# A change to a kernel

A Trainium2 kernel in raw Bass. Each change is traced through the code before it is run; then its result is given, and at the end why.

## The inputs

From the reference program:

~~~python
kernel_name = 'mk_prb_d2_jaxref_r8_318fe0'
~~~

The reference program's inputs, by name, type and shape:

~~~text
L0_attn_x: float32 [8, 256, 128]
L0_attn_gamma: float32 [1, 1, 128]
L0_attn_beta: float32 [1, 1, 128]
L0_attn_w_qkv: float32 [128, 384]
L0_attn_w_out: float32 [128, 128]
L0_attn_b_out: float32 [128]
L0_ffn_norm_scale: float32 [128]
L0_ffn_w_router: float32 [8, 128]
L0_ffn_w_up: float32 [8, 512, 128]
L0_ffn_w_down: float32 [8, 128, 256]
L1_attn_gamma: float32 [128]
L1_attn_w_q: float32 [128, 1024]
L1_attn_w_kv: float32 [128, 2048]
L1_attn_null_kv: float32 [16, 4, 64]
L1_attn_q_scale: float32 [64]
L1_attn_k_scale: float32 [64]
L1_attn_w_out: float32 [1024, 128]
L1_ffn_gate_w: float32 [8, 128]
L1_ffn_w13_weight: float32 [8, 512, 128]
L1_ffn_w2_weight: float32 [8, 128, 256]
~~~

## The kernel

This version passes the check below. Parts that the changes do not touch are left out, as marked.

~~~python
from contextlib import ExitStack
import numpy as np
import concourse.bass as bass
from concourse import mybir
F32 = mybir.dt.float32
F32R = mybir.dt.float32r
U32 = mybir.dt.uint32
ALU = mybir.AluOpType
ACT = mybir.ActivationFunctionType
AX = mybir.AxisListType
P = 128
B, S, D = 8, 256, 128
T = S // P
E = 8
HID = 256
HB = HID // P
H0, DH0 = 4, 32
H1, DH1 = 16, 64
# ... lines 19 to 24 stand in the diff
HALF = 8
# ... lines 26 to 31 stand in the diff
    return [float(np.float32(start * start ** i)) for i in range(H1)]
class Progress:
    def __init__(self, sem, names):
        self.sem, self.names, self.per = sem, list(names), len(names)
        self.index = {n: i + 1 for i, n in enumerate(self.names)}
        self.next = 0
    def __call__(self, name):
        assert self.names[self.next % self.per] == name, (name, self.names[self.next % self.per])
        self.next += 1
        return self.sem, 1
    def at(self, b, name):
        if isinstance(b, int):
            b = min(b, B - 1)
        return self.sem, b * self.per + (2 * self.per + self.index[name])
# ... lines 46 to 56 left out
def build(nc, x, w_small, w_up0, w_dn0, w_qkv1, w_out1, w_up1, w_dn1, null_k, null_v, consts, distance, out):
    ctx = ExitStack()
    with ctx:
        def sb(name, shape, dt=F32):
            return ctx.enter_context(nc.sbuf_tensor(name, shape, dt))
        def bank(name):
            return ctx.enter_context(nc.psum_tensor(name, [P, 512], F32))
        def sem(name):
            return ctx.enter_context(nc.semaphore(name))
        def progress(name, names):
            return Progress(sem(name), names)
        small = sb("small", [P, SMALL_COLS])
        cst = sb("cst", [P, CONST_COLS])
        up_h = [sb(f"up_h{i}", [P, E, 2 * HID], F32R) for i in range(2)]
        up_l = [sb(f"up_l{i}", [P, E, 2 * HID], F32R) for i in range(2)]
# ... lines 72 to 89 stand in the diff
        wout0, router0, router1 = (cols(small, SMALL, n) for n in ("wout0", "router0", "router1"))
        gamma0, beta0, rms_scale, gamma1 = (cols(small, SMALL, n) for n in ("gamma0", "beta0", "rms", "gamma1"))
        qs2, ks2 = (cols(small, SMALL, n) for n in ("qs2", "ks2"))
        b_out = cols(small, SMALL, "b_out")[0:1]
        ones_row = cols(cst, CONST, "ones")[0:1]
        x_in = sb("x_in", [P, T, D])
# ... lines 96 to 125 left out
        topi = [sb(f"topi{i}", [P, T, E], U32) for i in range(2)]
        topf = [sb(f"topf{i}", [P, T, 2]) for i in range(2)]
        tw = [sb(f"tw{i}", [P, 8, T]) for i in range(2)]
        one = [sb(f"one{i}", [P, 2, T, E]) for i in range(2)]
        cw = [sb(f"cw{i}", [P, T, E]) for i in range(2)]
        qk = sb("qk", [P, 2, T, HD1])
# ... lines 132 to 159 stand in the diff
        b_prT, b_pv, b_front = bank("b_prT"), bank("b_pv"), bank("b_front")
        def proj_bank(b, n):
            return turn_banks[n % 3] if isinstance(b, int) and b == 0 else b_front
        turn_banks = [b_front, *b_sim]
        small_in, const_in, up0_in, dn0_in = (sem(n) for n in ("small_in", "const_in", "up0_in", "dn0_in"))
        qkv_in, wout_in, up1_in, dn1_in, null_in, dist_in = (sem(n) for n in ("qkv_in", "wout_in", "up1_in", "dn1_in", "null_in", "dist_in"))
        half_set = sem("half_set")
        pad_set = sem("pad_set")
        bias_set = sem("bias_set")
# ... lines 169 to 174 stand in the diff
        PROJ = [f"proj{n}" for n in range(8)]
        VS = [f"v{n}" for n in range(4)]
        SS = lambda n: [f"ss{n}", f"floor{n}"]
        LN = lambda r: [f"stats{r}", f"aggr{r}", f"var{r}"]
        TOP = lambda r: [f"{n}{r}" for n in ("max", "idx", "idxf")]
        pe_f0 = progress("pe_f0", ["T0", "qk0", "vk0", "ctx", "mix", "out0"])
        act_f0 = progress("act_f0", ["xaT", "xfT", "kexp", "vk", "mix", "xfh", "topexp"])
        pool_f0 = progress("pool_f0", ["rstd0", "rstd1", "xfl"])
# ... lines 183 to 186 left out
        act_f1 = progress("act_f1", ["xaT1", "xfT1", "rexp0", "rexp1"] + [x for n in range(8) for x in (f"proj{n}", f"sq{n}")] + QKT + VS + ["xfh1"])
        pool_f1 = progress("pool_f1", ["rstd2", "rstd3", "start1"] + [x for n in range(8) for x in (f"rn{n}", f"nrm{n}")] + ["xfl1"])
# ... lines 189 to 194 left out
        dve_moe = [progress(f"dve_moe{i}", moe_order(i, ["ga", "hid"], ["y"])) for i in range(2)]
        def expert_before(b, layer, e):
            if e:
                return layer, b, e - 1
            return (0, b + 1, E - 1) if layer else (1, b - 2, E - 1)
        def head_order(per_step):
# ... lines 201 to 231 stand in the diff
                    if h and piece % 2 == 0:
                        scores(b, p, m0, m1)
                    if h and piece % 2:
                        values(b, p, m0, m1)
# ... lines 236 to 242 left out
        def nothing(*_):
            pass
        def all_rounds(engine, parts):
            in_round(-1, *parts, m1=False, h=False)
            with engine.Fori(0, B - 2) as b:
                in_round(b, *parts)
            in_round(B - 2, *parts, f0=False)
            in_round(B - 1, *parts, m0=False, f0=False, f1=False)
        block = ctx.enter_context(nc.Block())
        @block.sync
        def _(sp):
            sp.sem_inc(x_loaded, 16)
            sp.sem_inc(out_stored, 16)
            def load_x(b):
                sp.wait_ge(*dve_f0.at(b - 1, "start0"))
                sp.dma_start(x_in[:], x[b].rearrange("(t p) d -> p t d", p=P)).then_inc(x_loaded, 16)
            def store(b):
                sp.wait_ge(*dve_heads.at(b, f"add{STEPS // 4 - 1}"))
                sp.wait_ge(*dve_moe[1].at(b, f"y{E - 1}"))
                sp.dma_start(out[b].rearrange("(t p) d -> p t d", p=P), acc1[:]).then_inc(out_stored, 16)
            load_x(0)
            sp.dma_start(cst[:], consts).then_inc(const_in, 16)
            sp.dma_start(small[:], w_small).then_inc(small_in, 16)
            sp.dma_start(raw_up[0], w_up0).then_inc(up0_in, 16)
# ... lines 267 to 273 stand in the diff
            sp.dma_start(down[1][:].rearrange("p e a c -> p (e a c)"), w_dn1).then_inc(dn1_in, 16)
            load_x(1)
            with sp.Fori(0, B - 2) as b:
                load_x(b + 2)
                store(b)
            store(B - 2)
            store(B - 1)
# ... lines 281 to 296 stand in the diff
                if k == 18:
                    pool.wait_ge(*act_f0.at(b, "xfh"))
                    pool.wait_ge(*pe_moe[0].at(b - 1, f"u{E - 1}"))
                    nc.gpsimd.tensor_tensor(xf_l[0][:], xfT[:], xf_h[0][:].bitcast(F32), ALU.subtract)\
                        .then_inc(*pool_f0("xfl"))
            def front1(b, k):
                if k in (17, 18):
                    r = k - 15
                    pool.wait_ge(*dve_f1.at(b, f"var{r}"))
                    nc.gpsimd.tensor_tensor(rstd[r][:, 0:T], var[r][:, 0:T], halves[:, 0:T], ALU.pow)\
                        .then_inc(*pool_f1(f"rstd{r}"))
                if k == 24:
                    pool.wait_ge(*dve_moe[0].at(b, f"y{E - 1}"))
                    pool.wait_ge(*dve_moe[1].at(b - 1, "y0"))
                    pool.wait_ge(*dve_heads.at(b - 1, "add0"))
                    pool.sem_inc(pool_met, 1)
                    nc.gpsimd.tensor_copy(start1[:], acc0[:]).then_inc(*pool_f1("start1"))
                def piece_of(n):
                    return n // 4, n // 2 % 2, n % 2
                if 26 <= k < 34:
# ... lines 317 to 320 left out
                    nc.gpsimd.tensor_tensor(rn[:, w, t, hs], ss[:, w, t, hs], halves[:, 0:HALF], ALU.pow).then_inc(*pool_f1(f"rn{n}"))
                    part = qk[:, w, t, g * 512:g * 512 + 512].rearrange("p (h d) -> p h d", h=HALF)
                    pool.wait_ge(*pool_f1.at(b, f"rn{n}"))
                    nc.gpsimd.tensor_tensor(part, part, rn[:, w, t, hs].unsqueeze(2).to_broadcast([P, HALF, DH1]), ALU.mult)\
                        .then_inc(*pool_f1(f"nrm{n}"))
                if k == PIECES - 1:
                    pool.wait_ge(*act_f1.at(b, "xfh1"))
# ... lines 328 to 350 stand in the diff
                    nc.scalar.activation(xaT[:], b_front[:, 0:S], ACT.Identity, bias=beta0, scale=gamma0)\
                        .then_inc(*act_f0("xaT"))
                    act.wait_ge(*pool_f1.at(b - 2, "xfl1"))
                    nc.scalar.activation(xfT[:], b_front[:, S:2 * S], ACT.Copy, scale=rms_scale).then_inc(*act_f0("xfT"))
# ... lines 355 to 358 left out
                if k == 10:
                    act.wait_ge(*pe_f0.at(b, "vk0"))
                    nc.scalar.activation(vk[:].rearrange("p a t d -> p (a t d)"), b_front[:], ACT.Copy).then_inc(*act_f0("vk"))
                if k == 13:
                    act.wait_ge(*pe_f0.at(b, "mix"))
                    nc.scalar.activation(mix[:], b_front[:, 0:D], ACT.Copy).then_inc(*act_f0("mix"))
                if k == 36:
                    act.wait_ge(*dve_f0.at(b, "gap"))
                    nc.scalar.activation(tw[0][:, 1], tw[0][:, 0], ACT.Exp).then_inc(*act_f0("topexp"))
                if k == 17:
                    act.wait_ge(*pe_moe[0].at(b - 1, f"u{E - 1}"))
                    act.wait_ge(*act_f0.at(b, "xfT"))
                    nc.scalar.activation(xf_h[0][:], xfT[:], ACT.Copy).then_inc(*act_f0("xfh"))
            def front1(b, k):
                if k == 21:
                    act.wait_ge(*pe_f0.at(b + 1, "out0"))
                    act.wait_ge(*pool_f0.at(b + 1, "xfl"))
                    act.wait_ge(*pe_f1.at(b, "T1"))
                    nc.scalar.activation(xaT[:], b_front[:, 0:S], ACT.Copy, scale=gamma1).then_inc(*act_f1("xaT1"))
                    nc.scalar.activation(xfT[:], b_front[:, S:2 * S], ACT.Copy).then_inc(*act_f1("xfT1"))
                if k == 23:
                    act.wait_ge(*dve_f1.at(b, "nrmax"))
                    for t in range(T):
                        nc.scalar.activation(prob[:, t], rt[1][:, t], ACT.Exp, bias=tw[1][:, 0, t:t + 1],
                                             accum_out=tw[1][:, 1, t:t + 1]).then_inc(*act_f1(f"rexp{t}"))
                if 24 <= k < 32:
                    n = k - 24
                    act.wait_ge(*pe_f1.at(b, f"proj{n}"))
                    if n == 0:
                        act.wait_ge(up_lo[1], 1)
                        act.wait_ge(*pe_f1.at(b - 1, "qkT7"))
                    part = qk[:, n // 4, n // 2 % 2, n % 2 * 512:n % 2 * 512 + 512]
                    nc.scalar.activation(part, proj_bank(b, n)[:], ACT.Copy).then_inc(*act_f1(f"proj{n}"))
                    act.wait_ge(*act_f1.at(b, f"proj{n}"))
                    act.wait_ge(*(dve_f1.at(b, f"ss{n - 1}") if n else dve_f1.at(b - 1, "ss7")))
                    nc.scalar.activation(sq[:], part, ACT.Square).then_inc(*act_f1(f"sq{n}"))
                if 31 <= k < 39:
                    n = k - 31
                    w, t, g = n // 4, n // 2 % 2, n % 2
                    act.wait_ge(*pe_f1.at(b, f"qkT{n}"))
                    if n == 0:
# ... lines 400 to 412 stand in the diff
                if k == PIECES - 1:
                    act.wait_ge(*act_f1.at(b, "xfT1"))
                    act.wait_ge(*pe_moe[1].at(b - 1, f"u{E - 1}"))
                    nc.scalar.activation(xf_h[1][:], xfT[:], ACT.Copy).then_inc(*act_f1("xfh1"))
            def hidden(b, p, m0, m1):
                for layer, e in experts_at(p, m0, m1):
                    act.wait_ge(*pe_moe[layer].at(b + 1 - layer, f"g{e}"))
                    if e < 2:
                        l1, b1, e1 = expert_before(b + 1 - layer, layer, 0)
                        act.wait_ge(*dve_moe[l1].at(b1, f"hid{E - 2 + e}"))
                    else:
                        act.wait_ge(*dve_moe[layer].at(b + 1 - layer, f"hid{e - 2}"))
# ... lines 425 to 436 stand in the diff
                                             bias=mneg[:, qt, h:h + 1], accum_out=lsum[:, qt, h:h + 1])\
                            .then_inc(*act_heads(f"exp{ab}{p}"))
                for half in halves_at(p, 8):
                    act.wait_ge(*pe_heads.at(b, f"oT{half}"))
                    nc.scalar.activation(oT[:].rearrange("p a q -> p (a q)"), b_y[:], ACT.Copy)\
                        .then_inc(*act_heads(f"oT{half}"))
            def values(b, p, m0, m1):
                if 1 <= p <= STEPS:
                    p1 = p - 1
                    n1 = P * (p1 // HP + 1)
                    act.wait_ge(*pe_heads.at(b, f"prT{p1}"))
                    if p1 >= 3:
                        act.wait_ge(*pe_heads.at(b, f"pv{p1 - 3}"))
                    nc.scalar.activation(prT[p1 % 3][:, :, 0:n1], b_prT[:, 0:2 * n1].rearrange("p (a n) -> p a n", a=2),
                                         ACT.Copy).then_inc(*act_heads(f"prT{p1}"))
            def split_up0(parts):
                act.wait_ge(up0_in, 16)
                for c in parts:
                    nc.scalar.activation(quarter(up_h[0], c), quarter(raw_up[0], c), ACT.Copy).then_inc(up_hi[0], 1)
            def biases(heads):
                act.wait_ge(dist_in, 16)
                for h in heads:
                    nc.scalar.activation(bias[:, h], dist, ACT.Copy, scale=slopes()[h]).then_inc(bias_set, 1)
# ... lines 460 to 467 left out
            for k in range(13, 18):
                front0(0, k)
            act.wait_ge(up1_in, 16)
            nc.scalar.activation(up_h[1][:].rearrange("p e n -> p (e n)"), raw_up[1], ACT.Copy).then_inc(up_hi[1], 1)
# ... lines 472 to 477 stand in the diff
            for prog in (dve_f0, dve_f1, *dve_moe, dve_heads):
                dve.sem_inc(prog.sem, 2 * prog.per)
            nc.vector.memset(gpad[:], -1.0).then_inc(pad_set, 1)
            def layer_norm_stats(b, f, r, src, eps=LN_EPS):
# ... lines 482 to 485 left out
                dve.sem_inc(dve_met, 1)
# ... lines 487 to 490 left out
                nc.vector.tensor_scalar(var[r][:, 0:T], mv[r][:, :, 1], eps, None, ALU.add).then_inc(*f(f"var{r}"))
# ... lines 492 to 496 left out
            def top2_max(b, f, i, src):
# ... lines 498 to 501 left out
                dve.sem_inc(dve_met, 1)
# ... lines 503 to 508 left out
            def combine(b, f, i, w):
# ... lines 510 to 515 left out
                nc.vector.tensor_tensor(cw[i][:], one[i][:, 0], one[i][:, 1], ALU.add).then_inc(*f(f"cw{i}"))
            def front0(b, k):
                if k == 0:
                    dve.wait_ge(x_loaded, b * 16 + 32)
                    layer_norm_stats(b, dve_f0, 0, x_in)
                if k == 1:
                    dve.wait_ge(*pool_f0.at(b, "rstd0"))
# ... lines 523 to 528 stand in the diff
                    nc.vector.scalar_tensor_tensor(out=var[1][:, T:2 * T], in0=var[1][:, T:2 * T], scalar=RMS_EPS,
                                                   in1=mv[1][:, :, 1], op0=ALU.add, op1=ALU.add).then_inc(*dve_f0("ms"))
                if k == 3:
# ... lines 532 to 537 stand in the diff
                    dve.wait_ge(*dve_moe[0].at(b - 1, "y0"))
                    nc.vector.scalar_tensor_tensor(out=start0[:], in0=xn[:], scalar=2.0, in1=x_in[:], op0=ALU.mult, op1=ALU.add)\
                        .then_inc(*dve_f0("start0"))
                if k == 7:
# ... lines 542 to 544 left out
                if k == 9:
                    dve.wait_ge(*act_f0.at(b, "kexp"))
                    nc.vector.reciprocal(ksum[:, 1:2], ksum[:, 0:1]).then_inc(*dve_f0("rksum"))
# ... lines 548 to 550 left out
                if k == 12:
                    dve.wait_ge(const_in, 16)
                    dve.wait_ge(*pe_f0.at(b, "ctx"))
                    nc.vector.tensor_tensor(ctxT[:], b_front[:, 0:P], head_mask, ALU.mult).then_inc(*dve_f0("ctxT"))
                if k == 16:
                    dve.wait_ge(*dve_f0.at(b, "start0"))
                    dve.wait_ge(*pe_f0.at(b, "out0"))
                    nc.vector.tensor_tensor(start0[:].rearrange("p t d -> p (t d)"), b_front[:, 0:S],
                                            start0[:].rearrange("p t d -> p (t d)"), ALU.add).then_inc(*dve_f0("out0"))
# ... lines 560 to 582 left out
            def front1(b, k):
# ... lines 584 to 600 left out
                if 25 <= k < 33:
                    n = k - 25
                    dve.wait_ge(*act_f1.at(b, f"sq{n}"))
                    part = ss[:, n // 4, n // 2 % 2, n % 2 * 8:n % 2 * 8 + 8]
# ... lines 605 to 673 left out
            def expert_out(b, layer, e, m0):
                f, acc, start = dve_moe[layer], (acc0, acc1)[layer], (start0, start1)[layer]
                dve.wait_ge(*pe_moe[layer].at(b, f"dn{e}"))
                if e == 0 and layer == 0:
                    dve.wait_ge(*dve_f0.at(b, "cw0"))
                    dve.wait_ge(*pool_f1.at(b - 1, "start1"))
                if e == 0 and layer == 1:
                    dve.wait_ge(*dve_f1.at(b, "cw1"))
                    dve.wait_ge(*pool_f1.at(b, "start1"))
# ... lines 683 to 690 left out
            def outputs(b, p, m0, m1):
                for layer, e in experts_at(p - 1, m0, m1):
                    expert_out(b + 1 - layer, layer, e, m0)
            def hidden(b, p, m0, m1):
                for layer, e in experts_at(p, m0, m1):
# ... lines 696 to 725 stand in the diff
                    dve.wait_ge(*pe_heads.at(b, f"op{half}"))
                    begin = half == 0 and not (isinstance(b, int) and b == B - 1)
                    if begin:
                        dve.wait_ge(*pool_f1.at(b, "start1"))
                        dve.wait_ge(out_stored, b * 16 + 16)
                    nc.vector.tensor_tensor(acc1[:, half // 2], b_y[:, 0:D], (start1 if begin else acc1)[:, half // 2], ALU.add)\
                        .then_inc(*dve_heads(f"add{half}"))
                    dve.wait_ge(*dve_heads.at(b, f"add{half}"))
                for half in halves_at(p, 5):
# ... lines 735 to 750 stand in the diff
                    dve.wait_ge(*dve_heads.at(b, f"rl{half}"))
                    dve.wait_ge(*pe_heads.at(b, f"pvn{half}"))
                    nc.vector.tensor_tensor(o[:].rearrange("p (h d) -> p h d", h=HALF),
                                            b_pv[:].rearrange("p (h d) -> p h d", h=HALF),
                                            rl[:, q, h0:h0 + HALF].unsqueeze(2).to_broadcast([P, HALF, DH1]), ALU.mult)\
                        .then_inc(*dve_heads(f"o{half}"))
            def split_up0(parts):
                for c in parts:
                    dve.wait_ge(up_hi[0], c + 1)
                    nc.vector.tensor_tensor(quarter(up_l[0], c), quarter(raw_up[0], c), quarter(up_h[0], c).bitcast(F32), ALU.subtract)\
                        .then_inc(up_lo[0], 1)
            for k in range(8):
                front0(0, k)
# ... lines 764 to 770 stand in the diff
            dve.wait_ge(null_dve, 2)
            nc.vector.tensor_scalar(nk_ss[:, 0:2], nk_ss[:, 0:2], 1e-24, None, ALU.max).then_inc(null_dve, 1)
            split_up0((1, 2))
            for k in range(10, 13):
# ... lines 775 to 781 stand in the diff
            nc.vector.tensor_scalar(qscale[:], qscale[:], -SIM_SCALE, None, ALU.mult).then_inc(qscale_set, 1)
# ... lines 783 to 793 stand in the diff
            for prog in (pe_f0, pe_f1, *pe_moe, pe_heads):
                pe.sem_inc(prog.sem, 2 * prog.per)
            def matmul3(ps, w_h, w_l, x_h, x_l, start=True):
                nc.tensor.matmul(ps, w_h, x_h, start=start, stop=False, skip_group_check=True)
                nc.tensor.matmul(ps, w_h, x_l, start=False, stop=False, skip_group_check=True)
                return nc.tensor.matmul(ps, w_l, x_h, start=False, stop=True, skip_group_check=True)
            def turn_inputs(b, f, r):
                pe.wait_ge(const_in, 16)
                pe.wait_ge(*f.at(b, f"tin{r}"))
                for i in range(2 * T):
# ... lines 804 to 810 stand in the diff
                    pe.wait_ge(small_in, 16)
                    pe.wait_ge(*act_f0.at(b, "xfT"))
                    nc.tensor.matmul(b_front[:, 0:S], wq0, xaT[:], start=True, stop=True)
                    nc.tensor.matmul(b_front[:, S:2 * S], wk0, xaT[:], start=True, stop=True).then_inc(*pe_f0("qk0"))
# ... lines 815 to 826 left out
                if k == 13:
                    pe.wait_ge(*dve_f0.at(b, "ctxT"))
                    nc.tensor.matmul(b_front[:, 0:D], ctxT[:], wout0, start=True, stop=True).then_inc(*pe_f0("mix"))
# ... lines 830 to 846 left out
            def front1(b, k):
# ... lines 848 to 862 left out
                if 31 <= k < 39:
# ... lines 864 to 867 left out
                    for i in range(4):
                        hp = 4 * g + i
# ... lines 870 to 887 left out
            def shared_bank_free(b, steps):
                for p in steps:
                    for half in halves_at(p, 5):
                        pe.wait_ge(*dve_heads.at(b, f"pnT{half}"))
                    for half in halves_at(p, 8):
                        pe.wait_ge(*act_heads.at(b, f"oT{half}"))
                    for half in halves_at(p, 9):
                        pe.wait_ge(*dve_heads.at(b, f"add{half}"))
# ... lines 896 to 911 left out
            def hidden(b, p, m0, m1):
                for layer, e in experts_at(p, m0, m1):
                    expert_up(b + 1 - layer, layer, e)
            def scores(b, p, m0, m1):
                qt = p // HP
# ... lines 917 to 951 stand in the diff
                        ins = nc.tensor.transpose(b_y[:, i * P:(i + 1) * P], o[:, i * P:(i + 1) * P], ident)
                    ins.then_inc(*pe_heads(f"oT{half}"))
                for half in halves_at(p, 9):
                    pe.wait_ge(wout_in, 16)
                    pe.wait_ge(*act_heads.at(b, f"oT{half}"))
                    for i in range(4):
                        ins = nc.tensor.matmul(b_y[:, 0:D], oT[:, i], wout1[:, half % 2 * 4 + i], start=(i == 0), stop=(i == 3))
                    ins.then_inc(*pe_heads(f"op{half}"))
            def values(b, p, m0, m1):
                if 1 <= p <= STEPS:
# ... lines 962 to 972 stand in the diff
                    q3 = p3 // HP
                    if p3 % 4 == 0:
                        pe.wait_ge(*(dve_heads.at(b, f"o{p3 // 4 - 1}") if p3 else dve_heads.at(b - 1, f"o{STEPS // 4 - 1}")))
                    if p3 == 0:
                        pe.wait_ge(*act_f1.at(b, "v3"))
                    pe.wait_ge(*act_heads.at(b, f"prT{p3}"))
# ... lines 979 to 984 left out
                    ins.then_inc(*pe_heads(f"pv{p3}"))
                for half in halves_at(p, 6):
                    pe.wait_ge(*dve_heads.at(b, f"pnT{half}"))
                    nc.tensor.matmul(b_pv[:], pnT[:], nvbd[:, half % 2], start=False, stop=True, skip_group_check=True)\
                        .then_inc(*pe_heads(f"pvn{half}"))
            for k in range(PIECES):
                front0(0, k)
            pe.wait_ge(null_dve, 4)
# ... lines 993 to 995 left out
def table(widths):
    out, at = {}, 0
    for name, n in widths:
        out[name] = (at, n)
        at += n
# ... lines 1001 to 1007 stand in the diff
        at, n = CONST[name]
        c[:, at:at + n] = a
# ... lines 1010 to 1023 stand in the diff
    import concourse.bacc as _bacc
    from concourse import mybir as _mybir
    from concourse.bass_utils import run_bass_kernel_spmd as _run
    a = {k: _np.asarray(v) for k, v in inputs.items()}
# ... lines 1028 to 1037 left out
    null = a["L1_attn_null_kv"].reshape(H1, NULL, 2, DH1)
    null_k = null[:, :, 0].reshape(H1 * NULL, DH1)
    null_v = _np.zeros((HALF, NULL, T, HALF, DH1), null.dtype)
# ... lines 1041 to 1063 left out
~~~

## The check

Each version is built for the chip and then run in the instruction-level simulator with its race detector on. The run must end, and the outputs must be finite and agree with the reference within bounds. A version can fail by a data race, a semaphore race, a deadlock, NaN or inf, wrong values, a read of memory that it has not written, or a refusal by the build. The simulator fills memory that was never written with NaN and refuses most reads of bytes that still belong to an earlier tile.

## Change 1, to the kernel above

~~~diff
--- before.py
+++ after.py
@@ -19,6 +19,7 @@
 HD1 = H1 * DH1
 HP = H1 // 2
 NULL = 2
+KEYS = NULL + S
 SIM_SCALE = 8.0
 GROUPS = 4
 LN_EPS, RMS_EPS = 1e-5, 1e-6
@@ -26,6 +27,8 @@
 STEPS = T * HP
 ROUND = STEPS + 6
 PIECES = 2 * ROUND
+NULL_PARTS = (0, 32, 64)
+NULL_ROWS = 96
 FAR = 1e38
 def slopes():
     start = 2.0 ** (-2.0 ** (-(np.log2(H1) - 3.0)))
@@ -72,18 +75,16 @@
         down = [sb(f"down{i}", [P, E, HB, D]) for i in range(2)]
         qkv1 = sb("qkv1", [P, 3 * HD1])
         wout1 = sb("wout1", [P, HP, D])
-        bias = sb("bias", [P, H1, S])
+        bias = sb("bias", [P, H1, KEYS])
         nkw = sb("nkw", [NULL * H1, 2, DH1])
         nk_ss = sb("nk_ss", [NULL * H1, 4])
-        nkbd = sb("nkbd", [P, HP, 2 * NULL])
-        nvbd = sb("nvbd", [NULL * HALF, T, HALF * DH1])
+        nvbd = sb("nvbd", [NULL_ROWS, T, HALF * DH1], F32R)
         qscale = sb("qscale", [P, 1])
         halves = sb("halves", [P, 64])
         def cols(tile, table, name):
             at, n = table[name]
             return tile[:, at:at + n]
         ident = cols(cst, CONST, "ident")
-        null_bias = cols(cst, CONST, "null_bias").rearrange("p (t n) -> p t n", t=T)
         head_mask = cols(cst, CONST, "head_mask")
         iota8 = cols(cst, CONST, "iota8")
         wq0, wk0, wv0 = (cols(small, SMALL, n) for n in ("wq0", "wk0", "wv0"))
@@ -132,28 +133,28 @@
         sq = sb("sq", [P, HD1 // 2])
         ss = sb("ss", [P, 2, T, H1])
         rn = sb("rn", [P, 2, T, H1])
-        qkT = sb("qkT", [P, 2, HP, S])
+        qkT = sb("qkT", [P, HP * (S + KEYS)])
+        qT = qkT[:, 0:HP * S].rearrange("p (h n) -> p h n", h=HP)
+        kT = qkT[:, HP * S:].rearrange("p (h n) -> p h n", h=HP)
         v = sb("v", [P, T, HD1])
         th = [sb(f"th{i}", [P, HB * S]) for i in range(2)]
         hid = [sb(f"hid{i}", [P, HB, S]) for i in range(2)]
-        sn = sb("sn", [P, T, H1, NULL])
-        nmin = sb("nmin", [P, T, H1])
         mneg = sb("mneg", [P, T, H1])
         lsum = sb("lsum", [P, T, H1])
         rl = sb("rl", [P, T, H1])
-        prb = [sb(f"prb{i}", [P, 2, S]) for i in range(2)]
+        prb = [sb(f"prb{i}", [P, 2, KEYS]) for i in range(2)]
         prT = [sb(f"prT{i}", [P, 2, S]) for i in range(3)]
-        pnd = sb("pnd", [P, HALF, NULL])
-        pn = sb("pn", [P, HALF, NULL])
-        pnT = sb("pnT", [NULL * HALF, P])
+        pn3 = sb("pn3", [P, NULL_ROWS], F32R)
+        pnT = sb("pnT", [NULL_ROWS, P], F32R)
         o = sb("o", [P, HALF * DH1])
         oT = sb("oT", [P, 4, P])
-        raw_up = [qkT[:].rearrange("p a b c -> p (a b c)"), qk[:].rearrange("p a b c -> p (a b c)")]
+        raw_up = [qkT[:, 0:E * 2 * HID], qk[:].rearrange("p a b c -> p (a b c)")]
         dist = prb[0][:, 0]
         def quarter(t, c):
             flat = t if len(t.shape) == 2 else t[:].rearrange("p e n -> p (e n)")
             n = E * 2 * HID // 4
             return flat[:, c * n:(c + 1) * n]
+        raw_nv = v[0:NULL_ROWS].rearrange("p t (a n) -> p (t a) n", a=2)[:, 0:T]
         nk_sq = prT[0][0:NULL * H1, 0, 0:2 * DH1].rearrange("p (a d) -> p a d", a=2)
         b_gate, b_up, b_y = bank("b_gate"), bank("b_up"), bank("b_y")
         b_sim = [bank("b_simA"), bank("b_simB")]
@@ -169,6 +170,7 @@
         qscale_set = sem("qscale_set")
         up_hi, up_lo = [sem(f"up_hi{i}") for i in range(2)], [sem(f"up_lo{i}") for i in range(2)]
         null_dve, null_pool, null_pe = sem("null_dve"), sem("null_pool"), sem("null_pe")
+        nv_in, nv_zero, nv_high, nv_set = (sem(n) for n in ("nv_in", "nv_zero", "nv_high", "nv_set"))
         x_loaded, out_stored = sem("x_loaded"), sem("out_stored")
         dve_met, pool_met = sem("dve_met"), sem("pool_met")
         QKT = [f"qkT{n}" for n in range(8)]
@@ -201,31 +203,29 @@
             return [n for p in range(ROUND) for n in per_step(p)]
         def halves_at(p, late):
             return [(p - late) // 4] if p >= late and (p - late) % 4 == 0 and (p - late) // 4 < STEPS // 4 else []
-        def pair_order(p):
-            return ((1, "B"), (0, "A")) if p % HP == 0 else ((0, "A"), (1, "B"))
         def pe_head_steps(p):
             out = []
             if p < STEPS:
-                out += [f"null{p // HP}"] * (p % HP == 0) + [f"sim{ab}{p}" for _, ab in pair_order(p)]
+                out += [f"simA{p}", f"simB{p}"]
             out += [f"pnT{h}" for h in halves_at(p, 5)] + [f"oT{h}" for h in halves_at(p, 8)] + [f"op{h}" for h in halves_at(p, 9)]
             out += [f"prT{p - 1}"] * (1 <= p <= STEPS)
             out += [f"pv{p - 3}"] * (3 <= p < STEPS + 3)
             return out + [f"pvn{h}" for h in halves_at(p, 6)]
         def dve_head_steps(p):
-            out = [f"pnd{h}" for h in halves_at(p, 4)]
+            out = []
             if p < STEPS:
-                out += [f"sn{p // HP}", f"nmin{p // HP}"] * (p % HP == 0) + [f"sim{ab}{p}" for _, ab in pair_order(p)]
+                out += [f"simA{p}", f"simB{p}"]
             out += [f"add{h}" for h in halves_at(p, 9)]
-            out += [n for h in halves_at(p, 5) for n in (f"pnT{h}", f"l1_{h}", f"l2_{h}", f"rl{h}")]
+            out += [n for h in halves_at(p, 5) for n in (f"pnT{h}", f"rl{h}")]
             return out + [f"o{h}" for h in halves_at(p, 6)]
         def act_head_steps(p):
-            out = [f"pn{h}" for h in halves_at(p, 4)]
-            out += [f"exp{ab}{p}" for _, ab in pair_order(p)] if p < STEPS else []
+            out = [f"exp{ab}{p}" for ab in "AB"] if p < STEPS else []
             out += [f"oT{h}" for h in halves_at(p, 8)]
             return out + [f"prT{p - 1}"] * (1 <= p <= STEPS)
         pe_heads = progress("pe_heads", head_order(pe_head_steps))
         dve_heads = progress("dve_heads", head_order(dve_head_steps))
         act_heads = progress("act_heads", head_order(act_head_steps))
+        pool_heads = progress("pool_heads", [f"{n}{p}" for p in range(STEPS) for n in ("pnh", "pnl")])
         def in_round(b, scores, values, outputs, hidden, front0, front1, m0=True, m1=True, f0=True, f1=True, h=True):
             for p in range(ROUND):
                 for piece in (2 * p, 2 * p + 1):
@@ -267,7 +267,8 @@
             sp.dma_start(down[0][:].rearrange("p e a c -> p (e a c)"), w_dn0).then_inc(dn0_in, 16)
             sp.dma_start(dist, distance).then_inc(dist_in, 16)
             sp.dma_start(nkw[:].rearrange("p a d -> p (a d)"), null_k).then_inc(null_in, 16)
-            sp.dma_start(nvbd[:].rearrange("p a d -> p (a d)"), null_v).then_inc(null_in, 16)
+            for row in NULL_PARTS:
+                sp.dma_start(raw_nv[row:row + NULL * HALF].rearrange("p a d -> p (a d)"), null_v).then_inc(nv_in, 16)
             sp.dma_start(raw_up[1], w_up1).then_inc(up1_in, 16)
             sp.dma_start(qkv1[:], w_qkv1).then_inc(qkv_in, 16)
             sp.dma_start(wout1[:].rearrange("p h c -> p (h c)"), w_out1).then_inc(wout_in, 16)
@@ -281,16 +282,18 @@
             sp.wait_ge(out_stored, 16 * (B + 1))
         @block.gpsimd
         def _(pool):
-            for prog in (pool_f0, pool_f1):
+            for prog in (pool_f0, pool_f1, pool_heads):
                 pool.sem_inc(prog.sem, 2 * prog.per)
             nc.gpsimd.memset(halves[:], -0.5).then_inc(half_set, 1)
+            nc.gpsimd.memset(nvbd[:].bitcast(F32), 0.0).then_inc(nv_zero, 1)
+            nc.gpsimd.memset(pn3[:].bitcast(F32), 0.0).then_inc(nv_zero, 1)
             def front0(b, k):
                 if k == 0:
                     pool.wait_ge(half_set, 1)
                     pool.wait_ge(*dve_f0.at(b, "var0"))
                     nc.gpsimd.tensor_tensor(rstd[0][:, 0:T], var[0][:, 0:T], halves[:, 0:T], ALU.pow)\
                         .then_inc(*pool_f0("rstd0"))
-                if k == 1:
+                if k == 2:
                     pool.wait_ge(*dve_f0.at(b, "ms"))
                     nc.gpsimd.tensor_tensor(rstd[1][:], var[1][:], halves[:, 0:2 * T], ALU.pow)\
                         .then_inc(*pool_f0("rstd1"))
@@ -328,23 +331,45 @@
                     pool.wait_ge(*pe_moe[1].at(b - 1, f"u{E - 1}"))
                     nc.gpsimd.tensor_tensor(xf_l[1][:], xfT[:], xf_h[1][:].bitcast(F32), ALU.subtract)\
                         .then_inc(*pool_f1("xfl1"))
-            for k in range(2):
+            def scores(b, p, m0, m1):
+                if p < STEPS:
+                    if p >= 4 and p % 4 == 0:
+                        pool.wait_ge(*pe_heads.at(b, f"pnT{p // 4 - 1}"))
+                    if p == 0:
+                        pool.wait_ge(nv_zero, 2)
+                        pool.wait_ge(*pe_heads.at(b - 1, f"pnT{STEPS // 4 - 1}"))
+                    pool.wait_ge(*act_heads.at(b, f"expB{p}"))
+                    pool.sem_inc(pool_met, 1)
+                    at = p % 4 * 2 * NULL
+                    null = prb[p % 2][:, :, 0:NULL]
+                    part = pn3[:].rearrange("p (g c) -> p g c", c=32)[:, :, at:at + 2 * NULL].rearrange("p g (i j) -> p g i j", i=2)
+                    for g in (0, 2):
+                        ins = nc.gpsimd.tensor_copy(part[:, g], null)
+                    ins.then_inc(*pool_heads(f"pnh{p}"))
+                    pool.wait_ge(*pool_heads.at(b, f"pnh{p}"))
+                    nc.gpsimd.tensor_tensor(part[:, 1], null, part[:, 0].bitcast(F32), ALU.subtract).then_inc(*pool_heads(f"pnl{p}"))
+            for k in range(3):
                 front0(0, k)
             pool.wait_ge(null_dve, 3)
             nc.gpsimd.tensor_tensor(nk_ss[:, 2:4], nk_ss[:, 0:2], halves[0:NULL * H1, 0:2], ALU.pow).then_inc(null_pool, 1)
-            for k in range(2, PIECES):
+            for k in range(3, PIECES):
                 front0(0, k)
             pool.wait_ge(up_hi[1], 1)
             nc.gpsimd.tensor_tensor(up_l[1][:].rearrange("p e n -> p (e n)"), raw_up[1],
                                     up_h[1][:].rearrange("p e n -> p (e n)").bitcast(F32), ALU.subtract)\
                 .then_inc(up_lo[1], 1)
-            all_rounds(pool, (nothing, nothing, nothing, nothing, front0, front1))
+            pool.wait_ge(nv_high, 3)
+            pool.wait_ge(up_lo[1], 1)
+            low = slice(NULL_PARTS[2], NULL_PARTS[2] + NULL * HALF)
+            nc.gpsimd.tensor_tensor(nvbd[low], raw_nv[low], nvbd[low].bitcast(F32), ALU.subtract).then_inc(nv_set, 1)
+            pool.wait_ge(nv_set, 1)
+            all_rounds(pool, (scores, nothing, nothing, nothing, front0, front1))
         @block.scalar
         def _(act):
             for prog in (act_f0, act_f1, *act_moe, act_heads):
                 act.sem_inc(prog.sem, 2 * prog.per)
             def front0(b, k):
-                if k == 5:
+                if k == 6:
                     act.wait_ge(small_in, 16)
                     act.wait_ge(*pe_f1.at(b - 2, "v3"))
                     act.wait_ge(*pe_f0.at(b, "T0"))
@@ -400,13 +425,15 @@
                         act.wait_ge(qscale_set, 2)
                         act.wait_ge(up_lo[0], 4)
                         act.wait_ge(*pe_heads.at(b - 1, f"simB{STEPS - 1}"))
-                    nc.scalar.activation(qkT[:, w, 4 * g:4 * g + 4, t * P:(t + 1) * P],
+                    dst = kT[:, 4 * g:4 * g + 4, NULL + t * P:NULL + (t + 1) * P] if w else qT[:, 4 * g:4 * g + 4, t * P:(t + 1) * P]
+                    nc.scalar.activation(dst,
                                          turn_banks[n % 3][:].rearrange("p (h q) -> p h q", h=4), ACT.Copy,
                                          **({} if w else {"scale": qscale[:]})).then_inc(*act_f1(f"qkT{n}"))
                 if 38 <= k < 42:
                     n = k - 38
                     act.wait_ge(*pe_f1.at(b, f"v{n}"))
                     if n == 0:
+                        act.wait_ge(nv_set, 1)
                         act.wait_ge(*pe_heads.at(b - 1, f"pv{STEPS - 1}"))
                     nc.scalar.activation(v[:, n // 2, n % 2 * 512:n % 2 * 512 + 512], turn_banks[(8 + n) % 3][:], ACT.Copy)\
                         .then_inc(*act_f1(f"v{n}"))
@@ -425,12 +452,9 @@
                     nc.scalar.activation(th[e % 2][:], b_gate[:], ACT.Tanh, scale=0.5).then_inc(*act_moe[layer](f"th{e}"))
             def scores(b, p, m0, m1):
                 qt = p // HP
-                n = P * (qt + 1)
-                for half in halves_at(p, 4):
-                    act.wait_ge(*dve_heads.at(b, f"pnd{half}"))
-                    nc.scalar.activation(pn[:], pnd[:], ACT.Exp).then_inc(*act_heads(f"pn{half}"))
+                n = NULL + P * (qt + 1)
                 if p < STEPS:
-                    for i, ab in pair_order(p):
+                    for i, ab in enumerate("AB"):
                         h = 2 * (p % HP) + i
                         act.wait_ge(*dve_heads.at(b, f"sim{ab}{p}"))
                         nc.scalar.activation(prb[p % 2][:, i, 0:n], prb[p % 2][:, i, 0:n], ACT.Exp, scale=-1.0,
@@ -472,6 +496,11 @@
             for k in range(18, PIECES):
                 front0(0, k)
             biases(range(6, H1))
+            act.wait_ge(nv_in, 48)
+            act.wait_ge(nv_zero, 1)
+            for row in NULL_PARTS:
+                rows = slice(row, row + NULL * HALF)
+                nc.scalar.activation(nvbd[rows], raw_nv[rows], ACT.Copy).then_inc(nv_high, 1)
             all_rounds(act, (scores, values, nothing, hidden, front0, front1))
         @block.vector
         def _(dve):
@@ -523,6 +552,7 @@
                     normalise(xn, x_in, 0).then_inc(*dve_f0("xn0"))
                     dve.wait_ge(*dve_f0.at(b, "xn0"))
                     layer_norm_stats(b, dve_f0, 1, xn)
+                if k == 2:
                     nc.vector.tensor_tensor(var[1][:, T:2 * T], mv[1][:, :, 0], mv[1][:, :, 0], ALU.mult)\
                         .then_inc(*dve_f0("msq"))
                     dve.wait_ge(*dve_f0.at(b, "msq"))
@@ -532,6 +562,7 @@
                     dve.wait_ge(*pool_f0.at(b, "rstd1"))
                     dve.wait_ge(*pe_f1.at(b - 2, "T1"))
                     normalise(tin, xn, 1)
+                if k == 4:
                     for t in range(T):
                         ins = nc.vector.tensor_scalar(tin[:, T + t], xn[:, t], rstd[1][:, T + t:T + t + 1], None, ALU.mult)
                     ins.then_inc(*dve_f0("tin0"))
@@ -696,30 +727,19 @@
                     expert(b + 1 - layer, layer, e)
             def scores(b, p, m0, m1):
                 qt = p // HP
-                n = P * (qt + 1)
-                for half in halves_at(p, 4):
-                    q, h0 = half // 2, half % 2 * HALF
-                    dve.wait_ge(*dve_heads.at(b, f"simB{4 * half + 3}"))
-                    nc.vector.tensor_tensor(pnd[:], mneg[:, q, h0:h0 + HALF].unsqueeze(2).to_broadcast([P, HALF, NULL]),
-                                            sn[:, q, h0:h0 + HALF], ALU.subtract).then_inc(*dve_heads(f"pnd{half}"))
+                n = NULL + P * (qt + 1)
                 if p < STEPS:
-                    if p % HP == 0:
+                    if p == 0:
                         dve.wait_ge(bias_set, H1)
-                        dve.wait_ge(*pe_heads.at(b, f"null{qt}"))
-                        nc.vector.tensor_tensor(sn[:, qt].rearrange("p h j -> p (h j)"), b_sim[0][:, 0:NULL * H1], null_bias[:, qt],
-                                                ALU.add).then_inc(*dve_heads(f"sn{qt}"))
-                        dve.wait_ge(*dve_heads.at(b, f"sn{qt}"))
-                        nc.vector.tensor_tensor(nmin[:, qt], sn[:, qt, :, 0], sn[:, qt, :, 1], ALU.min)\
-                            .then_inc(*dve_heads(f"nmin{qt}"))
-                        dve.wait_ge(*dve_heads.at(b, f"nmin{qt}"))
-                    for i, ab in pair_order(p):
+                    for i, ab in enumerate("AB"):
                         h = 2 * (p % HP) + i
                         if p >= 2:
                             dve.wait_ge(*pe_heads.at(b, f"prT{p - 2}"))
+                            dve.wait_ge(*pool_heads.at(b, f"pnl{p - 2}"))
                         dve.wait_ge(*pe_heads.at(b, f"sim{ab}{p}"))
                         dve.sem_inc(dve_met, 1)
                         nc.vector.tensor_tensor_reduce(prb[p % 2][:, i, 0:n], b_sim[i][:, 0:n],
-                                                       bias[:, h, S - n:S], 1.0, nmin[:, qt, h:h + 1],
+                                                       bias[:, h, KEYS - n:KEYS], 1.0, float(np.finfo(np.float32).max),
                                                        ALU.add, ALU.min, mneg[:, qt, h:h + 1])\
                             .then_inc(*dve_heads(f"sim{ab}{p}"))
                 for half in halves_at(p, 9):
@@ -735,16 +755,10 @@
                     for before in halves_at(p, 9):
                         dve.wait_ge(*pe_heads.at(b, f"op{before}"))
                     dve.wait_ge(*pe_heads.at(b, f"pnT{half}"))
-                    nc.vector.tensor_copy(pnT[:], b_y[0:NULL * HALF, D:D + P]).then_inc(*dve_heads(f"pnT{half}"))
+                    nc.vector.tensor_copy(pnT[:], b_y[0:NULL_ROWS, D:D + P]).then_inc(*dve_heads(f"pnT{half}"))
                     q, h0 = half // 2, half % 2 * HALF
-                    dve.wait_ge(*act_heads.at(b, f"pn{half}"))
-                    nc.vector.tensor_tensor(rl[:, q, h0:h0 + HALF], pn[:, :, 0], pn[:, :, 1], ALU.add)\
-                        .then_inc(*dve_heads(f"l1_{half}"))
-                    dve.wait_ge(*dve_heads.at(b, f"l1_{half}"))
-                    nc.vector.tensor_tensor(rl[:, q, h0:h0 + HALF], rl[:, q, h0:h0 + HALF], lsum[:, q, h0:h0 + HALF], ALU.add)\
-                        .then_inc(*dve_heads(f"l2_{half}"))
-                    dve.wait_ge(*dve_heads.at(b, f"l2_{half}"))
-                    nc.vector.reciprocal(rl[:, q, h0:h0 + HALF], rl[:, q, h0:h0 + HALF]).then_inc(*dve_heads(f"rl{half}"))
+                    dve.wait_ge(*act_heads.at(b, f"expB{4 * half + 3}"))
+                    nc.vector.reciprocal(rl[:, q, h0:h0 + HALF], lsum[:, q, h0:h0 + HALF]).then_inc(*dve_heads(f"rl{half}"))
             def values(b, p, m0, m1):
                 for half in halves_at(p, 6):
                     q, h0 = half // 2, half % 2 * HALF
@@ -764,7 +778,7 @@
             split_up0((0,))
             for k in range(8, 10):
                 front0(0, k)
-            dve.wait_ge(null_in, 32)
+            dve.wait_ge(null_in, 16)
             nc.vector.tensor_tensor(nk_sq[:], nkw[:], nkw[:], ALU.mult).then_inc(null_dve, 1)
             dve.wait_ge(null_dve, 1)
             nc.vector.tensor_reduce(nk_ss[:, 0:2], nk_sq[:], AX.X, ALU.add).then_inc(null_dve, 1)
@@ -775,7 +789,6 @@
                 front0(0, k)
             dve.wait_ge(null_pool, 1)
             nc.vector.tensor_scalar(nkw[:], nkw[:], nk_ss[:, 2:3], None, ALU.mult).then_inc(null_dve, 1)
-            nc.vector.memset(nkbd[:], 0.0).then_inc(null_dve, 1)
             dve.wait_ge(small_in, 16)
             nc.vector.tensor_tensor(qscale[:], qs2, ks2, ALU.mult).then_inc(qscale_set, 1)
             dve.wait_ge(qscale_set, 1)
@@ -783,11 +796,12 @@
             split_up0((3,))
             for k in range(13, PIECES):
                 front0(0, k)
-            dve.wait_ge(null_dve, 5)
+            dve.wait_ge(up_lo[0], 4)
             dve.wait_ge(null_pe, 1)
             turned = b_pv[:, 0:NULL * H1].rearrange("p (h i j) -> p h i j", i=2, j=NULL)
-            nc.vector.tensor_copy(nkbd[0:DH1, :, 0:NULL], turned[0:DH1, :, 0]).then_inc(null_dve, 1)
-            nc.vector.tensor_copy(nkbd[DH1:P, :, NULL:2 * NULL], turned[DH1:P, :, 1]).then_inc(null_dve, 1)
+            for i in range(2):
+                ch = slice(i * DH1, (i + 1) * DH1)
+                nc.vector.tensor_copy(kT[ch, :, 0:NULL], turned[ch, :, i]).then_inc(null_dve, 1)
             all_rounds(dve, (scores, values, outputs, hidden, front0, front1))
         @block.tensor
         def _(pe):
@@ -804,7 +818,7 @@
                     ins = nc.tensor.transpose(b_front[:, i * P:(i + 1) * P], tin[:, i], ident)
                 return ins
             def front0(b, k):
-                if k == 5:
+                if k == 6:
                     pe.wait_ge(*act_f1.at(b - 2, "v3"))
                     turn_inputs(b, dve_f0, 0).then_inc(*pe_f0("T0"))
                 if k == 7:
@@ -917,35 +931,25 @@
                 toks = slice(qt * P, (qt + 1) * P)
                 if p < STEPS:
                     hp = p % HP
-                    if p % HP == 0:
-                        pe.wait_ge(null_dve, 7)
-                        if qt:
-                            pe.wait_ge(*dve_heads.at(b, f"simA{p - 1}"))
-                        else:
-                            pe.wait_ge(*dve_heads.at(b - 1, f"simA{STEPS - 1}"))
-                            pe.wait_ge(*act_f1.at(b, "v3"))
-                        for i in range(HP):
-                            ins = nc.tensor.matmul(b_sim[0][:, 4 * i:4 * i + 4], qkT[:, 0, i, toks], nkbd[:, i], start=True, stop=True,
-                                                   skip_group_check=True)
-                        ins.then_inc(*pe_heads(f"null{qt}"))
-                    for i, ab in pair_order(p):
+                    if p == 0:
+                        pe.wait_ge(null_dve, 6)
+                        pe.wait_ge(*act_f1.at(b, "v3"))
+                    for i, ab in enumerate("AB"):
                         ch = slice(i * DH1, (i + 1) * DH1)
-                        if p % HP == 0 and i == 0:
-                            pe.wait_ge(*dve_heads.at(b, f"sn{qt}"))
-                        elif p:
+                        if p:
                             pe.wait_ge(*dve_heads.at(b, f"sim{ab}{p - 1}"))
                         else:
                             pe.wait_ge(*dve_heads.at(b - 1, f"sim{ab}{STEPS - 1}"))
-                        nc.tensor.matmul(b_sim[i][:, 0:P * (qt + 1)], qkT[ch, 0, hp, toks], qkT[ch, 1, hp, 0:P * (qt + 1)],
-                                         start=True, stop=True).then_inc(*pe_heads(f"sim{ab}{p}"))
+                        n = NULL + P * (qt + 1)
+                        nc.tensor.matmul(b_sim[i][:, 0:n], qT[ch, hp, toks], kT[ch, hp, 0:n], start=True, stop=True)\
+                            .then_inc(*pe_heads(f"sim{ab}{p}"))
                 if halves_at(p, 5) + halves_at(p, 8) + halves_at(p, 9):
                     shared_bank_free(b, range(p - 3, p))
                     layer, e = [x for q in range(p - 1) for x in experts_at(q, m0, m1)][-1]
                     pe.wait_ge(*dve_moe[layer].at(b + 1 - layer, f"y{e}"))
                 for half in halves_at(p, 5):
-                    pe.wait_ge(*act_heads.at(b, f"pn{half}"))
-                    nc.tensor.transpose(b_y[0:NULL * HALF, D:D + P], pn[:].rearrange("p h j -> p (h j)"), ident)\
-                        .then_inc(*pe_heads(f"pnT{half}"))
+                    pe.wait_ge(*pool_heads.at(b, f"pnl{4 * half + 3}"))
+                    nc.tensor.transpose(b_y[0:NULL_ROWS, D:D + P], pn3[:].bitcast(F32), ident).then_inc(*pe_heads(f"pnT{half}"))
                 for half in halves_at(p, 8):
                     pe.wait_ge(*dve_heads.at(b, f"o{half}"))
                     for i in range(4):
@@ -962,11 +966,11 @@
                     p1 = p - 1
                     nc1 = p1 // HP + 1
                     pe.wait_ge(*(act_heads.at(b, f"prT{p1 - 1}") if p1 else act_heads.at(b - 1, f"prT{STEPS - 1}")))
-                    pe.wait_ge(*act_heads.at(b, f"exp{pair_order(p1)[1][1]}{p1}"))
+                    pe.wait_ge(*act_heads.at(b, f"expB{p1}"))
                     for i in range(2):
                         for c in range(nc1):
                             ins = nc.tensor.transpose(b_prT[:, (i * nc1 + c) * P:(i * nc1 + c + 1) * P],
-                                                      prb[p1 % 2][:, i, c * P:(c + 1) * P], ident)
+                                                      prb[p1 % 2][:, i, NULL + c * P:NULL + (c + 1) * P], ident)
                     ins.then_inc(*pe_heads(f"prT{p1}"))
                 if 3 <= p < STEPS + 3:
                     p3 = p - 3
@@ -1001,7 +1005,7 @@
     return out, at
 SMALL, SMALL_COLS = table([("wq0", P), ("wk0", P), ("wv0", P), ("wout0", D), ("router0", E), ("router1", E), ("b_out", D),
                            ("gamma0", 1), ("beta0", 1), ("rms", 1), ("gamma1", 1), ("qs2", 1), ("ks2", 1)])
-CONST, CONST_COLS = table([("ident", P), ("ones", P), ("null_bias", T * NULL * H1), ("head_mask", P), ("iota8", E)])
+CONST, CONST_COLS = table([("ident", P), ("ones", P), ("head_mask", P), ("iota8", E)])
 def constants():
     c = np.zeros((P, CONST_COLS), np.float32)
     def put(name, a):
@@ -1010,14 +1014,11 @@
     row = np.arange(P)[:, None]
     put("ident", np.eye(P))
     put("ones", 1.0)
-    slope = np.array(slopes(), np.float32)
-    gone = np.arange(T)[None, :, None, None] * P + row[:, :, None, None] + NULL - np.arange(NULL)[None, None, None, :]
-    put("null_bias", (gone * slope[None, None, :, None]).astype(np.float32).reshape(P, -1))
     put("head_mask", (row // DH0) == (np.arange(P)[None, :] // DH0))
     put("iota8", np.arange(E)[None, :])
     return c
 def distances():
-    d = P + np.arange(P)[:, None] - np.arange(S)[None, :]
+    d = P + NULL + np.arange(P)[:, None] - np.arange(KEYS)[None, :]
     return np.where(d < 0, np.float32(FAR), d.astype(np.float32))
 def kernel(**inputs):
     import numpy as _np
~~~

### Trace

1. The hunks, in order.
 - `KEYS` = 258, `NULL_PARTS`, `NULL_ROWS` = 96.
 - `bias` widens to 258; `nkbd`, `null_bias`, `sn`, `nmin`, `pnd` and `pn` go; `nvbd`, `pn3` and `pnT` become 96-row or 96-column F32R.
 - `qkT` becomes flat with 4112 columns, split into `qT` and `kT`; `prb` widens; `raw_nv` aliases `v`.
 - New semaphores `nv_in`, `nv_zero`, `nv_high`, `nv_set`, and progress `pool_heads`; the head orders lose names.
 - SP loads `null_v` three times.
 - Pool gains memsets, a low-part subtraction and `scores`; its `rstd1` moves to piece 2.
 - ACT: T0 evacuation at piece 6, new destination for `qkT`, a wait before `v`, longer exps, `nvbd` high parts.
 - DVE: front0 is spread over pieces 1 to 4, the reduce takes an immediate, `rl` comes from `lsum`, `kT` null columns are written.
 - PE: one score matmul with nulls, a 96-row transpose.
 - `distances` is rebuilt.

2. Bias numbers. `d = P + NULL + row - col` over 258 columns. For qt=0, n=130 and the slice is columns 128..257, so entry j has distance row+2-j: nulls get row+2 and row+1, key c (j=c+2) gets row-c. For qt=1, n=258: nulls get row+130 and row+129, key c gets 128+row-c. The removed `gone` formula gives the same null distances. Negative ones remain FAR, times slopes below 1, hence finite.

3. Layout of `qkT`. `HP*(S+KEYS)` = 8*514 = 4112; `kT` starts at 2048 and has 8*258 = 2064 columns. `raw_up[0]` covers 0:4096, so the null columns overlap it. Can DVE write nulls while the split still reads? DVE has `wait_ge(up_lo[0], 4)`; each low quarter waited on `up_hi[0] >= c+1`, so both readers are past. ACT later writes only columns `NULL + t*P` onward, so the nulls survive every round.

4. `null_dve` count: square 1, reduce 2, max 3, scale 4, and with the memset gone the two copies make 5 and 6. PE's early wait stays at 4; its score wait is 6. These agree. `null_in` receives one DMA, matching the new 16.

5. Null values. Three DMAs put 16x1024 values into `raw_nv` rows 0, 32 and 64, inside `v`; ACT waits `nv_in` 48, the full total. `nvbd` was zeroed by the first Pool memset; ACT waits `nv_zero` 1, and the pn3 memset follows in the same Pool queue. Pool waits `nv_high` 3, subtracts rows 64..79 and increments `nv_set`. Could ACT overwrite `v` too soon? At k=38 it has `act.wait_ge(nv_set, 1)`. Pool and ACT do this work before `all_rounds`, so that wait is reachable.

6. Products. Pool puts high at groups 0 and 2, low at group 1, in columns `32g + 4*(p%4) + 2i + j`. Transposed, rows 0 hold high against nv high, 32 low against nv high, 64 high against nv low. Rows between are zero in both operands. Row index 2*head+j matches `null_v`'s (HALF, NULL). Written before read: all 16 columns per group are filled by four steps, the rest by the memset, guarded by `nv_zero` 2. K=96, N=512 fp32 fits one bank.

7. `prb` reuse. DVE at p writes `prb[p%2]` after `prT{p-2}` and the new `pnl{p-2}`. At p=0 and 1 there is no such wait; is Pool's last read of the previous round ordered? PE's `pnT3` waits `pnl15`, and DVE's own `pnT3` copy waits PE's `pnT3`. That closes it. `pn3` reuse: Pool at p=4, 8, 12 waits `pnT{p//4-1}`, and at p=0 the previous round's `pnT3`.

8. Does that Pool wait deadlock? PE issues `pnT0` at step 5 while Pool waits at step 4. PE step 5 needs DVE sim4 (needs `pnl2`) and `pnl3`, both behind Pool already. Pending Pool pieces 8 and 9 hold no front work. At p=8 Pool stands at piece 16 until PE step 9, piece 18; pending are `rstd2` at 17 and `rstd3`, `xfl` at 18. PE's pnT1 needs sim8, `pnl7`, ACT's `oT0`, and the y of experts up to step 7, issued by DVE in `outputs` at step 8. A cycle would need DVE to wait on `rstd2` before that y. The DVE consumer of `rstd2` lies in lines 584-600, left out; front0's pattern puts a consumer one piece after its rstd, which would be piece 18, after step 8. No printed line forms the cycle.

9. At p=12 Pool waits for PE piece 26 with `start1` (piece 24) pending. Users of `start1` in that round name the previous batch: layer 1 and `add0` use b, layer 0 uses b+1-1. So nothing before piece 26 needs it. Pool's rn pieces 26..33 need DVE pieces 25..32, whose scores need `pnl{p-2}`, already issued by Pool. The last trip, p=15, has no pn3 wait, and past STEPS Pool's scores does nothing.

10. Order of names. PE: simA, simB, pnT, oT, op, then prT, pv, pvn. DVE: sims, add, pnT, rl, then o. ACT: expA, expB, oT, prT. Pool: pnh, pnl per p. Each matches its code, so the assertion holds, and Pool preloads `2 * prog.per` for `pool_heads`.

11. Front0 shift. DVE k=1 uses `rstd0` (Pool 0), k=2 makes ms, Pool k=2 makes `rstd1`, DVE k=3 uses it, k=4 completes `tin0`, PE turns at 6, ACT evacuates at 6, PE reads `xfT` at 7. `start0` falls into k=4; its y0 belongs to DVE itself, earlier. In the prologue Pool runs three pieces before `null_dve` 3, and DVE runs eight before raising it.

12. Softmax. The reduce starts from the fp32 maximum and folds nulls and keys, so `mneg` is the true minimum; `lsum` includes the nulls. `rl` waits `expB{4*half+3}`. PE transposes from column NULL. Score matmuls write 130 or 258 columns, within a bank, after DVE's previous sim.

13. Operand legality. Pool touches only SBUF. The F32R memset goes through an F32 view with zero, exact in either format; whether the builder objects is not shown, and the Trainium skill does not say. SBUF does not grow, since removed tiles offset `pn3` and the wider tiles.

14. Weighing: no fault followed from the printed lines. The riskiest new access is Pool's read of `prb` nulls against DVE's overwrite two steps later, closed by `dve.wait_ge(*pool_heads.at(b, f"pnl{p - 2}"))`. The remaining doubt is the Pool wait at p=8 against left-out lines, and the F32R memset. The forecast is a pass.

Verdict before the run: it passes the check (chance of passing: 77 in 100).

### Result

The version passed the check.

## Why change 1 passed

A near version failed with a data race:

~~~text
RaceCondition: Serialization hazard (Pool instruction with Q7 core 4 reading SBUF partitions 64-79 then Pool instruction with Q7 core 0 reading SBUF partitions 64-79): the earlier instruction is Pool instruction #13 and engine Pool is only synchronized with Pool instructions through #11 when the current instruction issues; two Q7 cores both reading, or both writing, the same 16 SBUF partitions at the same time can corrupt data and hang the Pool engine (seen on trn2 hardware). Make the Pool engine wait for the earlier instruction's completion before it issues the current one.
Earlier instruction:
[cut]
~~~

From that version to this one:

~~~diff
--- before.py
+++ after.py
@@ -360,6 +360,8 @@
                 .then_inc(up_lo[1], 1)
             pool.wait_ge(nv_high, 3)
+            pool.wait_ge(up_lo[1], 1)
             low = slice(NULL_PARTS[2], NULL_PARTS[2] + NULL * HALF)
             nc.gpsimd.tensor_tensor(nvbd[low], raw_nv[low], nvbd[low].bitcast(F32), ALU.subtract).then_inc(nv_set, 1)
+            pool.wait_ge(nv_set, 1)
             all_rounds(pool, (scores, nothing, nothing, nothing, front0, front1))
         @block.scalar
~~~

The riskiest place is the new Pool subtraction on `nvbd[low]`. It starts at partition 64, while its neighbours on the Pool queue start at 0: before it the `up_l[1]` subtraction over 128 partitions, after it the first Pool instruction of `all_rounds`.

Pool cores are counted from an operand's start partition. Partitions 64-79 therefore belong to core 0 in the `low` instruction and to core 4 in the full-width one. Queue order does not keep the Q7 cores apart; the GPSIMD page says so, and the message states the rule that decides here: two cores reading, or both writing, the same 16 partitions need a completion wait between the instructions.

The near version lacked `pool.wait_ge(up_lo[1], 1)` and `pool.wait_ge(nv_set, 1)`. Its message has core 4 reading 64-79, then core 0 reading 64-79. That order fits the `up_l[1]` subtraction followed by `low`, so the first wait likely prevents it; the printed message names only "Pool instruction #13" for the earlier one. The second wait guards the mirrored pair after `low`; that pair alone is not run. Here `up_lo[1]` is raised by the subtraction itself, so value 1 means completion.

On a chip. No chip run of this version is shown, and a pass in the simulator leaves that open.

The trace in hindsight. The forecast was right, but the trace did not close the real risk. Step 5 quotes the subtraction of "rows 64..79" and weighs only data order; the two Pool self-waits around it and the core mapping go unmentioned. Step 14's "riskiest new access", the `prb` overwrite, is truly closed by the `pnl` wait, but it is not the place that broke.

Step 9's "PE piece 26" is right: at p=12 Pool waits for `pnT2`, which `halves_at(p, 5)` puts at p=13, and the printed line `if h and piece % 2 == 0:` runs scores in piece 2p, which is 26.

Step 11 is false in two details. DVE runs ten front0 pieces, `range(8)` and then `range(8, 10)`, before it first raises `null_dve`, not eight. At piece 7 the printed PE lines wait for the `xfT` step but read `xaT`. Step 5's "first Pool memset" is the second on the queue, after the `halves` memset; it is the first to raise `nv_zero`. None of these slips changes the ordering that the steps argue for.

The pass settles the doubts on the p=8 wait and the F32R memset for the build and simulator. Step 8 rested on left-out lines.

To carry over. When a change adds a Pool instruction whose operands start at a partition other than its queue neighbours' start, check for a completion wait on both sides, since the cores are counted from the start partition.
